# A change to a kernel

A Trainium2 kernel in raw Bass. Each change is traced through the code before it is run; then its result is given, and at the end why.

## The inputs

The reference program's inputs, by name, type and shape:

~~~text
x: float32 [128, 32, 128]
ctx_1024: float32 [128, 257, 128]
mask_BxSxS2_ik1: int32 [128, 32, 257]
L0_xattn_Wq: float32 [128, 128]
L0_xattn_bq: float32 [128]
L0_xattn_Wk: float32 [128, 128]
L0_xattn_bk: float32 [128]
L0_xattn_Wv: float32 [128, 128]
L0_xattn_bv: float32 [128]
L0_xattn_Wo: float32 [128, 128]
L0_xattn_bo: float32 [128]
L0_attn_w_q: float32 [128, 128]
L0_attn_w_k: float32 [128, 32]
L0_attn_w_v: float32 [128, 32]
L0_attn_w_o: float32 [128, 128]
L0_ffn_Wg: float32 [128, 8]
L0_ffn_W1: float32 [8, 128, 256]
L0_ffn_W2: float32 [8, 256, 128]
~~~

## The kernel

This version passes the check below. Parts that the changes do not touch are left out, as marked.

~~~python
from contextlib import ExitStack
import numpy as np
import concourse.bass as bass
from concourse import mybir
F32 = mybir.dt.float32
I32 = mybir.dt.int32
F32R = mybir.dt.float32r
BF16 = mybir.dt.bfloat16
ALU = mybir.AluOpType
ACT = mybir.ActivationFunctionType
AX_X = mybir.AxisListType.X
P = 128
HD = 8
NG = 4
SQ = 32
BT = P // SQ
BIG = float(2.0 ** 100)
EPS = 1e-5
def shape_constants(B, S):
    c = np.arange(P)
    one = np.float32
    out = {}
# ... lines 23 to 38 left out
_CONSTS = ["ident", "headmask", "rope", "same_expert", "earlier_tile", "rank", "head16", "same_query"]
def perceiver_block(nc, x, ctx_in, mask, Wq, bq, Wk, bk, Wv, bv, Wo, bo,
                    w_q, w_k, w_v, w_o, Wg, W1, W2,
                    c_ident, c_head, c_rope, c_same, c_earlier, c_rank, c_head16, c_query, out):
    NB, S, D = x.shape
    S2 = ctx_in.shape[1]
    T = NB * S
    NT = T // P
    KC = (S2 - 1) // P
    E, F = Wg.shape[1], W1.shape[2]
    FC = F // P
    CAP = max(1, T // E)
    assert (D, S, NB % BT, S2 - KC * P, E) == (P, SQ, 0, 1, 8)
    SCALE = 1.0 / float(np.sqrt(np.float32(HD)))
    HALVES = NT // 16
    NP = NB // 2
    KEYS = KC * P
    with ExitStack() as ctx:
        def sb(name, shape, dt=F32):
            return ctx.enter_context(nc.sbuf_tensor(name, shape, dt))
        def sem(name):
            return ctx.enter_context(nc.semaphore(name))
        banks01 = [ctx.enter_context(nc.psum_tensor(f"bank{i}", [P, 512], F32)) for i in range(2)]
        EB = ctx.enter_context(nc.psum_tensor("energy", [P, NG, 512], F32))
        banks67 = [ctx.enter_context(nc.psum_tensor(f"bank{i}", [P, 512], F32)) for i in (6, 7)]
        psum = [banks01[0][:, :], banks01[1][:, :]] + [EB[:, k, :] for k in range(NG)] \
# ... lines 65 to 69 left out
        earlier = sb("earlier", [P, P])
# ... lines 71 to 77 left out
        SEL_Q = sb("SEL_Q", [P, P], BF16)
        bias = sb("bias", [P, 3])
        brow = sb("brow", [1, P])
        BROW = sb("BROW", [P, P])
# ... lines 82 to 89 left out
        X = sb("X", [P, NT, P])
        QT = sb("QT", [P, T])
        OT = sb("OT", [P, T])
# ... lines 93 to 97 left out
        STAT = sb("STAT", [P, NT, BT, 2, NG])
        ML = sb("ML", [P, NT], I32)
        MLB = sb("MLB", [P, NT])
        VL = sb("VL", [P, P])
# ... lines 102 to 104 left out
        KB = sb("KB", [P, 4, BT, NG, SQ])
        VB = sb("VB", [P, 4, BT, NG, HD])
# ... lines 107 to 110 left out
        def sbc(name, shape, dt=F32):
            return cross.enter_context(nc.sbuf_tensor(name, shape, dt))
        KLT = sbc("KLT", [P, NB])
        KLB = sbc("KLB", [P, NB, 16])
        DIFF = sbc("DIFF", [P, 2, 4, NT, NG])
        MIN = sbc("MIN", [P, 4, NT, NG])
        TOTAL = sbc("TOTAL", [P, 4, NT, NG])
        COEF = sbc("COEF", [P, 2, NT, 4 * NG])
        VLT = sbc("VLT", [P, NT, P])
        OC = sbc("OC", [P, 2, BT * P])
        CX = sbc("CX", [P, 4, 2, KEYS // 32, 32])
        MK = sbc("MK", [P, 4, 2, KEYS], I32)
        MZ = sbc("MZ", [P, 4, 2, KEYS], BF16)
        CT = sbc("CT", [P, 2, 2 * KEYS])
        KS = sbc("KS", [P, 2, 2 * KEYS])
        VT = sbc("VT", [P, 4, 2 * KEYS])
        QB = sbc("QB", [P, 2, BT, 4, SQ])
        PR = sbc("PR", [P, BT, NG, KEYS])
        PT = sbc("PT", [P, 2, 2, NG, KEYS])
# ... lines 130 to 132 left out
        XH = sb("XH", [P, T], F32R)
        XL = sb("XL", [P, T], F32R)
        QKR = sb("QKR", [P, 4, 2, P])
        QD = sb("QD", [P, 4, BT, 4, SQ])
        SP = sb("SP", [P, 4, BT, P])
        TQ = sb("TQ", [P, 4, 4, P])
        SX = sb("SX", [P, 4, 16, SQ])
# ... lines 140 to 142 left out
        SO = sb("SO", [P, 4, P])
        w1_s = sb("w1_s", [P, E, F])
        w2_s = sb("w2_s", [P, E, FC, P])
        SPREAD = TQ
        RTO = xg
        OTP = SX
        ELAST = DIFF[:, 1, :, :, :]
        CLAST = xt[:, 0, :]
        CLT = xt[:, 1, :]
        v_last = nc.dram_tensor("v_last", (NB, P), F32, kind="Internal").ap()
        assert NB == P
        PRB = sb("PRB", [P, NT, E])
        rmx = sb("rmx", [P, NT])
        PRT = sb("PRT", [P, HALVES, P])
# ... lines 157 to 163 left out
        SEL = sb("SEL", [P, NT, E])
        KEY = sb("KEY", [P, NT, E])
        RT = sb("RT", [P, NT, E])
        any_ = sb("any_", [P, NT])
        GATE = sb("GATE", [P, NT, E])
        HT = [[TQ[:, FC * k + j, :, :].rearrange("p w c -> p (w c)") for j in range(FC)] for k in range(2)]
        LATE = 3
        KEPT = [[OT[:, e * 512:(e + 1) * 512] for e in range(E)],
                [(KB if e < 4 else QD)[:, e % 4, :, :, :].rearrange("p b h q -> p (b h q)") for e in range(E)],
                [(SX if e < 4 else SP)[:, e % 4, :, :].rearrange("p b k -> p (b k)") for e in range(E)]]
        NLX = 4
# ... lines 175 to 195 left out
        pe_v = sem("pe_v")
        pe_s = sem("pe_s")
        pe_t = sem("pe_t")
        ev_l = sem("ev_l")
        ev_k = sem("ev_k")
        ev_w = sem("ev_w")
        ev_t = sem("ev_t")
        ev_o = sem("ev_o")
        pe_o = sem("pe_o")
        pool_c = sem("pool_c")
        pool_o = sem("pool_o")
        pool_q = sem("pool_q")
        pool_m = sem("pool_m")
# ... lines 209 to 298 left out
        def wait_reuse(eng, s, v):
            if not (isinstance(v, int) and v <= 0):
                eng.wait_ge(s, v)
        def pair(i, r):
            return 4 * i + r, r % 4, 2 * i + r // 2
        def step_range(eng, step):
            for p in range(8):
                step(p // 4, p % 4)
            with eng.Fori(2, NP // 4 - 1) as i:
                for r in range(4):
                    step(i, r)
            for p in range(NP - 4, NP):
                step(p // 4, p % 4)
        def pipeline(eng, stages, n, width, lags):
            def step(t, j):
                for lag, body in stages:
                    if not isinstance(t, int) or 0 <= t - lag < n:
                        body(t - lag, (j - lag) % width)
            fill = width * ((lags + width - 1) // width + 1)
# ... lines 318 to 325 left out
        def mm(o, l, r, start=True, stop=True):
            return nc.tensor.matmul(o, l, r, start=start, stop=stop, skip_group_check=True)
        def tr(o, i, n=P):
            return nc.tensor.transpose(o, i, ident[0:n, 0:n])
# ... lines 330 to 333 left out
        N_Q = 16 * (len(small_q) + 3 + 1)
        N_X = 16 * len(small_x)
        N_S = 16 * (len(small_s) + 1 + NG)
        @block.sync
        def _(sp):
# ... lines 339 to 343 left out
            def load_pair(p, k, first):
                if not first:
                    sp.wait_ge(ev_l, p - 3)
                for e in range(2):
                    for b in range(4):
                        rows = slice(32 * b, 32 * b + 32)
                        sp.dma_start(CX[rows, k, e, :, :],
                                     ctx_in[bass.ds(2 * p + e, 1), 0:KEYS, rows]
                                     .rearrange("a (n j) i -> j (a n) i", j=32)).then_inc(ld_ctx[k], 16)
                if not first:
                    sp.wait_ge(pool_m, p - 3)
                for e in range(2):
# ... lines 356 to 368 left out
            for b in range(BT):
                sp.dma_start(VLT[b * SQ:(b + 1) * SQ, :, :],
                             v_last.rearrange("(i b a) c -> b a i c", b=BT, a=1)[b].broadcast_to([SQ, NT, P]))\
                    .then_inc(ld_vl, 16)
            with sp.Fori(1, NP // 4) as i:
                for k in range(4):
                    load_pair(i * 4 + k, k, False)
            sp.wait_ge(ev_o, NP)
            sp.dma_start(w1_s[:, :, :], W1.rearrange("e c f -> c e f")).then_inc(ld_ffn, 16)
            sp.dma_start(w2_s[:, :, :, :], W2.rearrange("e (j f) c -> f e j c", f=P)).then_inc(ld_ffn, 16)
            def store(g):
                sp.dma_start(out_tiles[:, bass.ds(g * 4, 4), :], X[:, bass.ds(g * 4, 4), :]).then_inc(st_out, 16)
# ... lines 381 to 388 left out
        def _(act):
            act.dma_start(CLAST, ctx_in[:, KC * P, :]).then_inc(ld_last, 16)
            for dst, src in small_q:
                act.dma_start(dst[:, :], src).then_inc(ld_q, 16)
            for j, bvec in enumerate((bq, bk, bv)):
                act.dma_start(bias[:, j:j + 1], bvec.rearrange("(c a) -> c a", a=1)).then_inc(ld_q, 16)
            act.dma_start(brow[:, :], bo.rearrange("(a c) -> a c", a=1)).then_inc(ld_q, 16)
            act.wait_ge(warm_ok, 1)
            GX = NT // NLX // 4
            def root(u, h):
                if u % GX == 0:
                    act.wait_ge(n0_std, u // GX + 1)
                    part = std[:, u * 4:(u + GX) * 4]
                    nc.scalar.activation(part, part, ACT.Sqrt).then_inc(n0_rstd, 1)
            def evac_x(u, h):
                act.wait_ge(n0_tr, u + 1)
                wait_reuse(act, n0_q, u - 1)
                nc.scalar.activation(xg[:, h, :], psum[h][:, :], ACT.Copy).then_inc(n0_xt, 1)
            def evac_q(u, h):
                act.wait_ge(n0_q, u + 1)
                nc.scalar.activation(QT[:, bass.ds(u * 512, 512)], psum[2 + h][:, :], ACT.Identity,
                                     bias=qbias[:, :], scale=-SCALE).then_inc(n0_qt, 1)
            for u in range(NT // 4 + 1):
                if u < NT // 4:
                    root(u, u % 2)
                    evac_x(u, u % 2)
                if u == 1:
                    act.wait_ge(n0_bias, 1)
                if u:
                    evac_q(u - 1, (u - 1) % 2)
            def evac_k(i, r):
                p, k, t = pair(i, r)
                act.wait_ge(pe_k, p + 1)
                wait_reuse(act, pe_s, p - 1)
                nc.scalar.activation(KS[:, k % 2, :], psum[0][:, :], ACT.Identity, bias=bias[:, 1:2])\
                    .then_inc(ev_k, 1)
            def evac_values(i, r):
                p, k, t = pair(i, r)
                act.wait_ge(pe_v, p + 1)
                wait_reuse(act, pe_o, 2 * p - 6)
                nc.scalar.activation(VT[:, k, :], psum[6], ACT.Copy).then_inc(ev_w, 1)
            def exponents(i, r, g):
                p, k, t = pair(i, r)
                act.wait_ge(dve_min, 4 * p + (g + 1))
                for e in range(2):
                    b = 2 * (k % 2) + e
                    nc.scalar.activation(PR[:, b, g, :], EB[:, g, e * KEYS:(e + 1) * KEYS], ACT.Exp,
                                         bias=STAT[:, bass.ds(t, 1), b, 1, g:g + 1].rearrange("p a g -> p (a g)"),
                                         scale=-1.0,
                                         accum_out=STAT[:, bass.ds(t, 1), b, 0, g:g + 1]
                                         .rearrange("p a g -> p (a g)")).then_inc(act_exp, 1)
            def evac_out(i, r):
                q, k, t = pair(i, r)
                act.wait_ge(pe_o, 2 * q + 2)
                if not (isinstance(q, int) and q < 4):
                    act.wait_ge(pool_o, t - 1)
                half = slice((k % 2) * 2 * P, (k % 2) * 2 * P + 2 * P)
                nc.scalar.activation(OC[:, (k // 2) % 2, half], psum[6][:, half], ACT.Copy).then_inc(ev_o, 1)
            def step(i, r):
                p, k, t = pair(i, r)
                start = isinstance(p, int)
                if not (start and not 1 <= p < NP - 1):
                    evac_k(i, r + 1)
                if not (start and p < 1):
                    evac_values(i, r)
                exponents(i, r, 0)
                exponents(i, r, 1)
                if not (start and p < 2):
                    evac_out(i, r - 2)
                exponents(i, r, 2)
                exponents(i, r, 3)
            nc.scalar.activation(warm[:, :], warm[:, :], ACT.Exp)
            evac_k(0, 0)
            evac_values(0, 0)
            evac_k(0, 1)
            act.wait_ge(vl_ok, 1)
            act.dma_start(v_last, VL[:, :]).then_inc(st_vl, 16)
            step_range(act, step)
            evac_out(NP // 4, -2)
            act.wait_ge(m_diff, 4)
            nc.scalar.activation(DIFF[:, :, :, :, :], DIFF[:, :, :, :, :], ACT.Exp).then_inc(m_exp, 1)
            evac_out(NP // 4, -1)
            def spread(u, j):
                if u % 2 == 0:
                    act.wait_ge(m_coef, u + 1)
                wait_reuse(act, pe_ra, u - 1)
                nc.scalar.activation(SPREAD[:, j, :, :].rearrange("p i (h d) -> p (i h) d", d=HD),
                                     COEF[:, 0, 4 * u:4 * u + 4, :].rearrange("p i (h a) -> p (i h) a", a=1)
                                     .broadcast_to([P, 64, HD]), ACT.Copy).then_inc(act_spread, 1)
            def evac_inverse(u, j):
                act.wait_ge(pe_ra, u + 1)
                wait_reuse(act, pool_t1, u - 1)
                nc.scalar.activation(RTO[:, j, :], psum[6 + j][:, :], ACT.Copy).then_inc(act_r, 1)
            for u in range(NT // 4 + 1):
                if u < NT // 4:
                    spread(u, u % 2)
                if u:
                    evac_inverse(u - 1, (u - 1) % 2)
            act.wait_ge(ld_ffn, 32)
            nc.scalar.activation(W1H[:, :, :], w1_s[:, :, :], ACT.Copy).then_inc(w1_h, 1)
            act.wait_ge(n1_std, 1)
            nc.scalar.activation(std[:, :], std[:, :], ACT.Sqrt).then_inc(n1_rstd, 1)
            nc.scalar.activation(warm[:, :], warm[:, :], ACT.Exp)
            def centre(t, j):
                wait_reuse(act, a_tr, t - 3)
                nc.scalar.activation(xn[:, 0, j, :], X[:, bass.ds(t, 1), :].rearrange("p a c -> p (a c)"), ACT.Identity,
                                     bias=shift[:, bass.ds(t, 1)], scale=rstd[:, bass.ds(t, 1)]).then_inc(a_xn, 1)
            def evac_xt(t, j):
                act.wait_ge(a_tr, t + 1)
                wait_reuse(act, a_v, t - 3)
                nc.scalar.activation(xt[:, j, :], psum[0][:, 0:P], ACT.Copy).then_inc(a_xt, 1)
            def exp_scores(t, j):
                act.wait_ge(a_sx, t + 1)
                nc.scalar.activation(SX[:, j, :, :], SX[:, j, :, :], ACT.Exp, scale=SCALE).then_inc(a_ex, 1)
            def evac_probs(t, j):
                act.wait_ge(a_pt, t + 1)
                wait_reuse(act, a_o, t - 3)
                nc.scalar.activation(SP[:, j, :, :].rearrange("p b k -> p (b k)"), psum[6][:, :],
                                     ACT.Copy).then_inc(a_sp, 1)
            def evac_o(t, j):
                act.wait_ge(a_o, t + 1)
                wait_reuse(act, a_wo, t - 3)
                nc.scalar.activation(SO[:, j, :], psum[7][:, 0:P], ACT.Copy).then_inc(a_so, 1)
            def own_values(t, j):
                act.wait_ge(a_v, t + 1)
                wait_reuse(act, a_o, t - 3)
                for g in range(NG):
                    rows = slice(g * 32, g * 32 + 32)
                    last = nc.scalar.activation(VB[rows, j, :, g, :],
                                                psum[1][rows, 0:P].rearrange("p (b k d) -> p b k d", b=BT, k=NG)
                                                [:, :, g, :], ACT.Copy)
                last.then_inc(a_vb, 1)
            def own_keys(t, j):
                act.wait_ge(a_qk, t + 1)
                wait_reuse(act, a_s, t - 3)
                for g in range(NG):
                    rows = slice(g * 32, g * 32 + 32)
                    last = nc.scalar.activation(KB[rows, j, :, g, :],
                                                QKR[rows, j, 1, :].rearrange("p (b k) -> p b k", b=BT), ACT.Copy)
                last.then_inc(a_kb, 1)
            act.wait_ge(zero_ok, 1)
# ... lines 530 to 535 left out
            def evac_router(u, h):
                act.wait_ge(r_tr, u + 1)
                wait_reuse(act, r_lg, u - 1)
                wait_reuse(act, r_xl, u - 1)
                nc.scalar.activation(xg[:, h, :], psum[h][:, :], ACT.Copy).then_inc(r_xt, 1)
                nc.scalar.activation(XH[:, bass.ds(u * 512, 512)], psum[h][:, :], ACT.Copy).then_inc(r_xh, 1)
            pipeline(act, [(0, evac_router)], NT // 4, 2, 2)
            act.wait_ge(t_act, 1)
            nc.scalar.activation(PRB[:, :, :], PRB[:, :, :], ACT.Exp).then_inc(t_exp, 1)
            nc.scalar.activation(warm[:, :], warm[:, :], ACT.Gelu)
            def gelu(i, e):
                u = i * E + e
                for j in range(FC):
                    act.wait_ge(f_h, u * FC + (j + 1))
                    if j == 0 and not (isinstance(u, int) and u < 2):
                        act.wait_ge(f_y, u - 1)
                    nc.scalar.activation(HT[e % 2][j], psum[2 * (e % 2) + j][:, :], ACT.Gelu)\
                        .then_inc(f_g, 1)
            def keep(i, e):
                act.wait_ge(f_y, i * E + e + 1)
                nc.scalar.activation(KEPT[i][e], psum[4 + e % 2][:, :], ACT.Copy).then_inc(f_keep, 1)
            for u in range(LATE * E):
                gelu(u // E, u % E)
# ... lines 559 to 565 left out
        def _(pool):
# ... lines 567 to 574 left out
            def queries_by_head(t, k, first):
                if not first:
                    pool.wait_ge(pe_s, 2 * t - 2)
                nc.gpsimd.tensor_tensor(
                    QB[:, k, :, :, :],
                    QT[:, bass.ds(t * P, P)].rearrange("p (b a q) -> p b a q", b=BT, a=1).broadcast_to([P, BT, 4, SQ]),
                    headmask[:, :].rearrange("p (a h c) -> p a h c", a=1, c=1).broadcast_to([P, BT, 4, SQ]),
                    ALU.mult).then_inc(pool_q, 1)
            def masked_keys(k):
                nc.gpsimd.tensor_scalar(MZ[:, k, :, :], MK[:, k, :, :], 0.0, None, ALU.is_equal).then_inc(pool_m, 1)
            def keep_own(t, k):
                pool.wait_ge(ev_o, 2 * t + 2)
                own = OC[:, k, :].rearrange("p (b h q) -> p b h q", b=BT, h=4)
                nc.gpsimd.tensor_tensor(
                    own, own, headmask[:, :].rearrange("p (a h c) -> p a h c", a=1, c=1).broadcast_to([P, BT, 4, SQ]),
                    ALU.mult).then_inc(pool_c, 1)
                pool.wait_ge(pool_c, 2 * t + 1)
                nc.gpsimd.tensor_tensor(own[:, :, 0:2], own[:, :, 0:2], own[:, :, 2:4], ALU.add).then_inc(pool_c, 1)
                pool.wait_ge(pool_c, 2 * t + 2)
                nc.gpsimd.tensor_tensor(OT[:, bass.ds(t * P, P)].rearrange("p (b q) -> p b q", b=BT),
                                        own[:, :, 0], own[:, :, 1], ALU.add).then_inc(pool_o, 1)
            def tile(i, h, first):
                t = 2 * i + h
                for e in range(2):
                    pool.wait_ge(ld_mask[2 * h + e], 32 * i + 32)
                queries_by_head(t, h, first)
                for e in range(2):
                    masked_keys(2 * h + e)
                if not (isinstance(t, int) and t < 3):
                    keep_own(t - 3, (h + 1) % 2)
            tile(0, 0, True)
# ... lines 606 to 624 left out
            def coefficients(c):
                cs = slice(8 * c, 8 * c + 8)
                pool.wait_ge(m_inv, c + 1)
                for w in range(2):
                    nc.gpsimd.tensor_tensor(COEF[:, w, cs, :].rearrange("p i (g k) -> p k i g", g=NG),
                                            DIFF[:, w, :, cs, :], TOTAL[:, :, cs, :], ALU.mult).then_inc(m_coef, 1)
            def last_values(u, j):
                if u % 2 == 0:
                    pool.wait_ge(m_coef, u + 2)
                wait_reuse(pool, pe_rb, u - 1)
                nc.gpsimd.tensor_tensor(SPREAD[:, 2 + j, :, :].rearrange("p i (h d) -> p (i h) d", d=HD),
                                        VLT[:, 4 * u:4 * u + 4, :].rearrange("p i (h d) -> p (i h) d", d=HD),
                                        COEF[:, 1, 4 * u:4 * u + 4, :].rearrange("p i (h a) -> p (i h) a", a=1)
                                        .broadcast_to([P, 64, HD]), ALU.mult).then_inc(pool_clv, 1)
            def weigh_out(u, j):
                pool.wait_ge(act_r, u + 1)
                wait_reuse(pool, dve_otn, u - 1)
                nc.gpsimd.tensor_tensor(OTP[:, j, :, :].rearrange("p n k -> p (n k)"), OT[:, u * 512:(u + 1) * 512],
                                        RTO[:, j, :], ALU.mult).then_inc(pool_t1, 1)
            pool.wait_ge(pool_o, NT)
            pool.wait_ge(ld_vl, 16 * BT)
            for u in range(NT // 4 + 1):
# ... lines 647 to 654 left out
            def rotate(t, j):
                pool.wait_ge(a_tq, 2 * t + 2)
                wait_reuse(pool, a_s, t - 3)
                nc.gpsimd.tensor_tensor(QKR[:, j, :, :], TQ[:, j, 0::2, :], TQ[:, j, 1::2, :], ALU.add)\
                    .then_inc(a_qk, 1)
            def spread_queries(t, j):
                pool.wait_ge(a_qk, t + 1)
                nc.gpsimd.tensor_tensor(
                    QD[:, j, :, :, :],
                    QKR[:, j, 0, :].rearrange("p (b a q) -> p b a q", b=BT, a=1).broadcast_to([P, BT, 4, SQ]),
                    headmask[:, :].rearrange("p (a h c) -> p a h c", a=1, c=1).broadcast_to([P, BT, 4, SQ]),
                    ALU.mult).then_inc(a_qd, 1)
            def normalise_probs(t, j):
                pool.wait_ge(a_inv, t + 1)
                nc.gpsimd.tensor_tensor(
                    SX[:, j, :, :], SX[:, j, :, :],
                    sinv[:, j, :].rearrange("p (n a) -> p n a", a=1).broadcast_to([P, 16, SQ]),
                    ALU.mult).then_inc(a_pn, 1)
            pipeline(pool, [(2, rotate), (4, normalise_probs), (2, spread_queries)], NT, 4, 6)
            def input_rest(u, h):
                pool.wait_ge(r_xh, u + 1)
                nc.gpsimd.tensor_tensor(XL[:, bass.ds(u * 512, 512)], xg[:, h, :],
                                        XH[:, bass.ds(u * 512, 512)], ALU.subtract).then_inc(r_xl, 1)
            pipeline(pool, [(0, input_rest)], NT // 4, 2, 2)
        @block.tensor
        def _(pe):
            pe.wait_ge(ld_q, N_Q)
            pe.wait_ge(ld_last, 16)
            tr(psum[6][:, 0:P], CLAST).then_inc(pe_clt, 1)
            mm(psum[4][0:1, 0:P], bias[:, 2:3], wo_s[:, :]).then_inc(brow_pe, 1)
            pe.wait_ge(ones_ok, 1)
            pe.wait_ge(brow_ok, 1)
            mm(psum[5][:, 0:P], ones1[0:1, :], brow[0:1, :]).then_inc(brow_all, 1)
            def turn_norm(u, h):
                wait_reuse(pe, n0_xt, u - 1)
                for j in range(4):
                    pe.wait_ge(n0_xn, 4 * u + (j + 1))
                    last = tr(psum[h][:, j * P:(j + 1) * P], xn[:, h, j, :])
                last.then_inc(n0_tr, 1)
            def queries(u, h):
                pe.wait_ge(n0_xt, u + 1)
                wait_reuse(pe, n0_qt, u - 1)
                mm(psum[2 + h][:, :], wq_s[:, :], xg[:, h, :]).then_inc(n0_q, 1)
            pipeline(pe, [(0, turn_norm), (1, queries)], NT // 4, 2, 2)
            def keys(i, r):
                p, k, t = pair(i, r)
                pe.wait_ge(ev_l, p + 1)
                wait_reuse(pe, ev_k, p)
                mm(psum[0], wk_s[:, :], CT[:, k % 2, :]).then_inc(pe_k, 1)
            def values(i, r):
                p, k, t = pair(i, r)
                pe.wait_ge(ev_l, p + 1)
                wait_reuse(pe, ev_o, p - 2)
                for c in range(2 * KC):
                    last = mm(psum[6][:, c * P:(c + 1) * P], CT[:, k % 2, c * P:(c + 1) * P], wv_s[:, :])
                last.then_inc(pe_v, 1)
            def energies(i, r):
                p, k, t = pair(i, r)
                pe.wait_ge(pool_m, p + 1)
                wait_reuse(pe, act_exp, 8 * p)
                for g in range(NG):
                    rows = slice(32 * g, 32 * g + 32)
                    mm(EB[:, g, :], SEL_Q[rows, :], MZ[rows, k, :, :].rearrange("p e k -> p (e k)"), stop=False)
                pe.wait_ge(ev_k, p + 1)
                if k % 2 == 0:
                    pe.wait_ge(pool_q, t + 1)
                for e in range(2):
                    for g in range(NG):
                        rows = slice(32 * g, 32 * g + 32)
                        cols = slice(e * KEYS, (e + 1) * KEYS)
                        last = mm(EB[:, g, cols],
                                  QB[rows, (k // 2) % 2, 2 * (k % 2) + e, :, :].rearrange("p h q -> p (h q)"),
                                  KS[rows, k % 2, cols], start=False)
                last.then_inc(pe_s, 1)
            def turn(i, r, c):
                p, k, t = pair(i, r)
                half, e = c % 2, c // 2
                b = 2 * (k % 2) + e
                pe.wait_ge(act_exp, 8 * p + (4 * half + e + 3))
                wait_reuse(pe, ev_t, 4 * p + (e + 1 if half else e - 1))
                for w in range(2):
                    for j in range(KC):
                        col = (w * KC + j) * P
                        last = tr(psum[1 if e else 7][:, col:col + P], PR[:, b, 2 * half + w, j * P:(j + 1) * P])
                last.then_inc(pe_t, 1)
            def attend(i, r):
                p, k, t = pair(i, r)
                pe.wait_ge(ev_t, 4 * p + 4)
                pe.wait_ge(ev_w, min(p + 3, NP) if isinstance(p, int) else p + 3)
                wait_reuse(pe, ev_o, p)
                for e in range(2):
                    b = 2 * (k % 2) + e
                    for j in range(KC):
                        for g in range(NG):
                            c = (e * KC + j) * P + 32 * g
                            last = mm(psum[6][32 * g:32 * g + 32, b * P:(b + 1) * P], VT[:, k, c:c + 32],
                                      PT[:, k % 2, e, g, j * P:(j + 1) * P], start=(j == 0), stop=(j == KC - 1))
                    last.then_inc(pe_o, 1)
            def last_energies():
                pe.wait_ge(klb_ok, 1)
                pe.wait_ge(ev_k, NP)
                for t in range(NT):
                    for b in range(BT):
                        n = t * BT + b
                        last = mm(psum[0][32 * b:32 * b + 32, 16 * t:16 * t + 16], QT[:, n * SQ:(n + 1) * SQ],
                                  KLB[:, n, :])
                last.then_inc(pe_el, 1)
            def step(i, r):
                p, k, t = pair(i, r)
                start = isinstance(p, int)
                if not (start and p >= NP):
                    energies(i, r)
                if not (start and not 1 <= p <= NP):
                    turn(i, r - 1, 1)
                    turn(i, r - 1, 3)
                if not (start and p < 2):
                    attend(i, r - 2)
                if not (start and p + 2 >= NP):
                    keys(i, r + 2)
                if not (start and p >= NP):
                    turn(i, r, 0)
                if not (start and p + 1 >= NP):
                    values(i, r + 1)
                if not (start and p >= NP):
                    turn(i, r, 2)
            pe.wait_ge(n0_qt, NT // 4)
            pe.wait_ge(brow_sp, 1)
            pe.wait_ge(sel_ok, 1)
            pe.wait_ge(ld_wx, N_X)
            pe.wait_ge(dve_clt, 1)
            mm(psum[4][:, 0:P], CLT, wv_s[:, :]).then_inc(pe_vl, 1)
            mm(psum[5][:, 0:P], wk_s[:, :], CLT).then_inc(pe_kl, 1)
            keys(0, 0)
            values(0, 0)
            keys(0, 1)
            pe.wait_ge(vl_ok, 1)
            pe.wait_ge(klt_ok, 1)
            step_range(pe, step)
            last_energies()
            step(NP // 4, 0)
            pe.wait_ge(act_exp, 4 * NB)
            for k in range(4):
                for b in range(BT):
                    last = mm(psum[2 + k][32 * b:32 * b + 32, 0:NT * 2 * NG],
                              ident[32 * k:32 * k + 32, 32 * k:32 * k + 32],
                              STAT[32 * k:32 * k + 32, :, b, :, :].rearrange("p i s g -> p i (s g)"))
            last.then_inc(pe_stat, 1)
            step(NP // 4, 1)
            def turn_inverse(u, j):
                pe.wait_ge(act_spread, u + 1)
                if u < 2:
                    pe.wait_ge(ev_o, NP)
                wait_reuse(pe, act_r, u - 1)
                for i in range(4):
                    last = tr(psum[6 + j][:, i * P:(i + 1) * P], SPREAD[:, j, i, :])
                last.then_inc(pe_ra, 1)
            def turn_last(u, j):
                pe.wait_ge(pool_clv, u + 1)
                if u < 2:
                    pe.wait_ge(ev_t, 4 * NP)
                wait_reuse(pe, dve_otn, u - 1)
                for i in range(4):
                    last = tr(psum[j][:, i * P:(i + 1) * P], SPREAD[:, 2 + j, i, :])
                last.then_inc(pe_rb, 1)
            def out_project(u, j):
                pe.wait_ge(dve_otn, u + 1)
                wait_reuse(pe, dve_x1, u - 1)
                for i in range(4):
                    last = mm(psum[2 + j][:, i * P:(i + 1) * P],
                              OTP[:, 2 + j, :, :].rearrange("p n k -> p (n k)")[:, i * P:(i + 1) * P], wo_s[:, :])
                last.then_inc(pe_x1, 1)
            for u in range(NT // 4 + 1):
                if u < NT // 4:
                    turn_inverse(u, u % 2)
# ... lines 829 to 834 left out
            def turn_x(t, j):
                pe.wait_ge(a_xn, t + 1)
                wait_reuse(pe, a_xt, t)
                tr(psum[0][:, 0:P], xn[:, 0, j, :]).then_inc(a_tr, 1)
            def project(t, j):
                pe.wait_ge(a_xt, t + 1)
                wait_reuse(pe, a_tq, 2 * t - 2)
                for w in range(4):
                    last = mm(psum[2 + j % 2][:, w * P:(w + 1) * P], wqk[:, w, :], xt[:, j, :])
                last.then_inc(a_p, 1)
            def self_values(t, j):
                wait_reuse(pe, a_vb, t)
                for b in range(BT):
                    for g in range(4):
                        last = mm(psum[1][32 * g:32 * g + 32, 32 * b:32 * b + 32],
                                  xt[:, j, b * SQ:(b + 1) * SQ], sw_v[:, :])
                last.then_inc(a_v, 1)
            def scores(t, j):
                pe.wait_ge(a_kb, t + 1)
                pe.wait_ge(a_qd, t + 1)
                wait_reuse(pe, a_sx, t - 1)
                for b in range(BT):
                    last = mm(psum[4 + j % 2][:, b * P:(b + 1) * P],
                              QD[:, j, b, :, :].rearrange("p h q -> p (h q)"),
                              KB[:, j, b, :, :].rearrange("p h q -> p (h q)"))
                last.then_inc(a_s, 1)
            def turn_probs(t, j):
                pe.wait_ge(a_pn, t + 1)
                wait_reuse(pe, a_sp, t)
                for b in range(BT):
                    last = tr(psum[6][:, b * P:(b + 1) * P],
                              SX[:, j, 4 * b:4 * b + 4, :].rearrange("p n k -> p (n k)"))
                last.then_inc(a_pt, 1)
            def weigh_values(t, j):
                pe.wait_ge(a_sp, t + 1)
                pe.wait_ge(a_vb, t + 1)
                wait_reuse(pe, a_x2, t)
                for b in range(BT):
                    for g in range(4):
                        last = mm(psum[7][32 * g:32 * g + 32, b * SQ:(b + 1) * SQ],
                                  VB[:, j, b, :, :].rearrange("p h d -> p (h d)"),
                                  SP[:, j, b, g * SQ:(g + 1) * SQ])
                last.then_inc(a_o, 1)
            def project_out(t, j):
                pe.wait_ge(a_so, t + 1)
                mm(psum[7][:, P:2 * P], SO[:, j, :], sw_o[:, :]).then_inc(a_wo, 1)
# ... lines 881 to 883 left out
            def turn_router(u, h):
                wait_reuse(pe, r_xh, u - 1)
                for j in range(4):
                    pe.wait_ge(r_xn, 4 * u + (j + 1))
                    last = tr(psum[h][:, j * P:(j + 1) * P], xn[:, h, j, :])
                last.then_inc(r_tr, 1)
            def logits(u, h):
                pe.wait_ge(r_xt, u + 1)
                wait_reuse(pe, r_cp, u - 1)
                for j in range(4):
                    last = mm(psum[2 + h][:, j * E:(j + 1) * E], xg[:, h, j * P:(j + 1) * P], wg_s[:, :])
                last.then_inc(r_lg, 1)
# ... lines 896 to 900 left out
            def hidden(i, e):
                u = i * E + e
                for j in range(FC):
                    if not (isinstance(u, int) and u < 2):
                        pe.wait_ge(f_g, (u - 2) * FC + (j + 1))
                    for k, (w_part, x_part) in enumerate(((W1H, XL), (W1L, XH), (W1H, XH))):
                        last = mm(psum[2 * (e % 2) + j][:, :], w_part[:, e, j * P:(j + 1) * P],
                                  x_part[:, bass.ds(i * 512, 512)], start=(k == 0), stop=(k == 2))
                    last.then_inc(f_h, 1)
            def expand(i, e):
                u = i * E + e
                pe.wait_ge(f_g, u * FC + FC)
                if not (isinstance(u, int) and u < 2):
                    if isinstance(u, int) and u - 2 < LATE * E:
                        pe.wait_ge(f_keep, u - 1)
                    else:
# ... lines 917 to 954 left out
            def group(i, more):
                hidden(i, 0)
                for e in range(E):
                    if e + 1 < E:
                        hidden(i, e + 1)
                    if more and e < more:
                        router_step(steps - more + e)
                    expand(i, e)
# ... lines 963 to 966 left out
        def _(dve):
            V = nc.vector
            chain = [0]
            def link(ins):
                chain[0] += 1
                ins.then_inc(dve_c, 1)
                dve.wait_ge(dve_c, chain[0])
            def moments_to_rstd(st_sem, rs_sem, count=1, tiles=slice(0, NT), done=None):
                me, mo = stats[:, tiles, 1], stats[:, tiles, 4]
                V.tensor_tensor(mv[:, tiles, 0], me, mo, ALU.add).then_inc(dve_c, 1)
# ... lines 977 to 987 left out
                link(V.reciprocal(rstd[:, tiles], std[:, tiles]))
                if done is not None:
                    V.scalar_tensor_tensor(shift[:, tiles], mv[:, tiles, 0], -1.0, rstd[:, tiles], ALU.mult, ALU.mult)\
                        .then_inc(done, 1)
            def normalise(dst, src, tile):
                return V.tensor_scalar(dst, src,
                                       mv[:, bass.ds(tile, 1), 0], rstd[:, bass.ds(tile, 1)],
                                       ALU.subtract, ALU.mult)
            link(V.memset(thr[:, :], 1 << bits[0]))
            TX = NT // NLX
            def norm_queries(u, h):
                wait_reuse(dve, n0_tr, u - 1)
                for j in range(4):
                    t = u * 4 + j
                    normalise(xn[:, h, j, :], X[:, t, :], t).then_inc(n0_xn, 1)
            for q in range(NLX):
                dve.wait_ge(ld_x[q], 16)
                with dve.Fori(q * TX // 4, (q + 1) * TX // 4) as i:
                    for j in range(4):
                        V.bn_stats(stats[:, bass.ds(i * 4 + j, 1), :].rearrange("p a s -> p (a s)"),
                                   X[:, bass.ds(i * 4 + j, 1), :].rearrange("p a c -> p (a c)"))\
                            .then_inc(dve_st1, 1)
                dve.wait_ge(dve_st1, (q + 1) * TX)
                moments_to_rstd(n0_std, n0_rstd, q + 1, slice(q * TX, (q + 1) * TX))
                if q == 1:
                    dve.wait_ge(brow_all, 1)
                    V.tensor_copy(BROW[:, :], psum[5][:, 0:P]).then_inc(brow_sp, 1)
                    dve.wait_ge(pe_clt, 1)
                    V.tensor_copy(CLT, psum[6][:, 0:P]).then_inc(dve_clt, 1)
                if q == 0:
                    dve.wait_ge(ld_q, N_Q)
                    V.tensor_scalar(qbias[:, :], bias[:, 0:1], -SCALE, None, ALU.mult).then_inc(n0_bias, 1)
                    dve.wait_ge(brow_pe, 1)
                    V.tensor_tensor(brow[:, :], brow[:, :], psum[4][0:1, 0:P], ALU.add).then_inc(brow_ok, 1)
                for u in range(q * TX // 4, (q + 1) * TX // 4):
                    norm_queries(u, u % 2)
            dve.wait_ge(ld_s, N_S)
            qv = sw_q[:, :].rearrange("p (h a f) -> p h a f", h=NG * 4, a=2)
            kv = sw_k[:, :].rearrange("p (k g a f) -> p k g a f", k=NG, g=1, a=2)
            for a in range(2):
                for w, s in ((0, a), (1, 1 - a)):
                    V.tensor_copy(wqk[:, w, :].rearrange("p (h a f) -> p h a f", h=NG * 4, a=2)[:, :, a, :],
                                  qv[:, :, s, :])
                    last = V.tensor_copy(
                        wqk[:, 2 + w, :].rearrange("p (k g a f) -> p k g a f", k=NG, g=4, a=2)[:, :, :, a, :],
                        kv[:, :, :, s, :].broadcast_to([P, NG, 4, 4]))
            last.then_inc(wqk_ok, 1)
            def key_minimum(i, r, g):
                p, k, t = pair(i, r)
                b = 2 * (k % 2)
                if g == 0:
                    dve.wait_ge(pe_s, p + 1)
                V.tensor_reduce(STAT[:, bass.ds(t, 1), b:b + 2, 1, g:g + 1].rearrange("p a b g -> p (a b g)"),
                                EB[:, g, :].rearrange("p (e k) -> p e k", e=2), AX_X, ALU.min).then_inc(dve_min, 1)
            def evac_turned(i, r, c):
                p, k, t = pair(i, r)
                half, e = c % 2, c // 2
                dve.wait_ge(pe_t, 4 * p + (3 + e if half else 1 + e))
                if not half:
                    wait_reuse(dve, pe_o, 2 * p - 2)
                V.tensor_copy(PT[:, k % 2, e, 2 * half:2 * half + 2, :].rearrange("p g k -> p (g k)"),
                              psum[1 if e else 7]).then_inc(ev_t, 1)
            def turn_context(i, r):
                p, k, t = pair(i, r)
                dve.wait_ge(ld_ctx[k], 128 * (i + r // 4) + 128)
                wait_reuse(dve, pe_v, p - 1)
                V.transpose(CT[:, k % 2, :], CX[:, k, :, :, :].rearrange("p e n i -> p (e n i)")).then_inc(ev_l, 1)
            def step(i, r):
                p, k, t = pair(i, r)
                start = isinstance(p, int)
                last = start and p >= NP
                later = not (start and p < 1)
                if not last:
                    key_minimum(i, r, 0)
                    key_minimum(i, r, 1)
                if later:
                    evac_turned(i, r - 1, 1)
                if not last:
                    key_minimum(i, r, 2)
                    key_minimum(i, r, 3)
                if later:
                    evac_turned(i, r - 1, 3)
                if not last:
                    evac_turned(i, r, 0)
                if not (start and p + 3 >= NP):
                    turn_context(i, r + 3)
                if not last:
                    evac_turned(i, r, 2)
            turn_context(0, 0)
            dve.wait_ge(pe_vl, 1)
            V.tensor_copy(VL[:, :], psum[4][:, 0:P]).then_inc(vl_ok, 1)
            dve.wait_ge(pe_kl, 1)
            V.tensor_scalar(KLT[:, :], psum[5][:, 0:P], bias[:, 1:2], None, ALU.add).then_inc(klt_ok, 1)
            turn_context(0, 1)
            turn_context(0, 2)
            step_range(dve, step)
            step(NP // 4, 0)
            dve.wait_ge(pe_el, 1)
            dve.wait_ge(mlb_ok, 1)
            stat = EB[:, :, 0:NT * 2 * NG].rearrange("p k (i s g) -> p k i s g", i=NT, s=2)
            for k in range(4):
                V.tensor_tensor(ELAST[:, k, :, :],
                                psum[0].rearrange("p (i g k) -> p k i g", i=NT, g=NG)[:, k],
                                MLB[:, :].rearrange("p (i a) -> p i a", a=1).broadcast_to([P, NT, NG]),
                                ALU.add).then_inc(dve_c, 1)
            chain[0] += 4
            dve.wait_ge(dve_c, chain[0])
            dve.wait_ge(pe_stat, 1)
            for k in range(4):
                V.tensor_tensor(MIN[:, k, :, :], stat[:, k, :, 1, :], ELAST[:, k, :, :], ALU.min).then_inc(dve_c, 1)
            chain[0] += 4
            dve.wait_ge(dve_c, chain[0])
            V.tensor_tensor(ELAST, MIN[:, :, :, :], ELAST, ALU.subtract)
            for k in range(4):
                last = V.tensor_tensor(DIFF[:, 0, k, :, :], MIN[:, k, :, :], stat[:, k, :, 1, :], ALU.subtract)
                last.then_inc(m_diff, 1)
            dve.wait_ge(m_exp, 1)
            for k in range(4):
                V.tensor_tensor(TOTAL[:, k, :, :], DIFF[:, 0, k, :, :], stat[:, k, :, 0, :], ALU.mult)\
                    .then_inc(dve_c, 1)
            chain[0] += 4
            dve.wait_ge(dve_c, chain[0])
            link(V.tensor_tensor(TOTAL[:, :, :, :], TOTAL[:, :, :, :], DIFF[:, 1, :, :, :], ALU.add))
            def invert(c):
                part = TOTAL[:, :, 8 * c:8 * c + 8, :]
                V.reciprocal(part, part).then_inc(m_inv, 1)
            dve.wait_ge(x_biased, 1)
            def add_last(u, j):
                dve.wait_ge(pool_t1, u + 1)
                dve.wait_ge(pe_rb, u + 1)
                wait_reuse(dve, pe_x1, u - 1)
                V.tensor_tensor(OTP[:, 2 + j, :, :].rearrange("p n k -> p (n k)"),
                                OTP[:, j, :, :].rearrange("p n k -> p (n k)"), psum[j], ALU.add).then_inc(dve_otn, 1)
            def cross_residual(u, j):
                dve.wait_ge(pe_x1, u + 1)
                xi = X[:, 4 * u:4 * u + 4, :].rearrange("p i c -> p (i c)")
                V.tensor_tensor(xi, xi, psum[2 + j], ALU.add).then_inc(dve_x1, 1)
            def cross_statistics(u):
                dve.wait_ge(dve_x1, u + 1)
                for t in range(4 * u, 4 * u + 4):
                    V.bn_stats(stats[:, t, :], X[:, t, :]).then_inc(dve_st1, 1)
            invert(0)
            invert(1)
            for u in range(NT // 4 + 1):
                if u < NT // 4:
                    add_last(u, u % 2)
                if u in (0, 1):
                    invert(2 + u)
                if u:
                    cross_residual(u - 1, (u - 1) % 2)
                    cross_statistics(u - 1)
            dve.wait_ge(dve_st1, 2 * NT)
            moments_to_rstd(n1_std, n1_rstd, done=n1_shift)
            def rotary(t, j):
                dve.wait_ge(a_p, t + 1)
                wait_reuse(dve, a_qk, t - 3)
                for w in range(2):
                    V.tensor_tensor(
                        TQ[:, j, w::2, :].rearrange("p w (b s) -> p w b s", b=BT),
                        psum[2 + j % 2][:, :].rearrange("p (w b s) -> p w b s", w=4, b=BT)[:, w::2],
                        rope[:, w, :].rearrange("p (c d s) -> p c d s", c=1, d=1)
                        .broadcast_to([P, 2, BT, SQ]), ALU.mult).then_inc(a_tq, 1)
            def shift_scores(t, j):
                dve.wait_ge(a_s, t + 1)
                V.tensor_reduce(smx[:, j, :], psum[4 + j % 2][:, :].rearrange("p (n k) -> p n k", n=16), AX_X,
                                ALU.max).then_inc(a_mx, 1)
                wait_reuse(dve, a_pt, t - 3)
                dve.wait_ge(a_mx, t + 1)
                V.tensor_tensor(SX[:, j, :, :], psum[4 + j % 2][:, :].rearrange("p (n k) -> p n k", n=16),
                                smx[:, j, :].rearrange("p (n a) -> p n a", a=1).broadcast_to([P, 16, SQ]),
                                ALU.subtract).then_inc(a_sx, 1)
            def sum_probs(t, j):
                dve.wait_ge(a_ex, t + 1)
                V.tensor_reduce(ssum[:, j, :], SX[:, j, :, :], AX_X, ALU.add).then_inc(a_sum, 1)
            def invert_sums(t, j):
                dve.wait_ge(a_sum, t + 1)
                V.reciprocal(sinv[:, j, :], ssum[:, j, :]).then_inc(a_inv, 1)
            def residual(t, j):
                dve.wait_ge(a_wo, t + 1)
                xi = X[:, bass.ds(t, 1), :].rearrange("p a c -> p (a c)")
                V.tensor_tensor(xi, xi, psum[7][:, P:2 * P], ALU.add).then_inc(a_x2, 1)
            def statistics(t, j):
                dve.wait_ge(a_x2, t + 1)
                V.bn_stats(stats[:, bass.ds(t, 1), :].rearrange("p a s -> p (a s)"),
                           X[:, bass.ds(t, 1), :].rearrange("p a c -> p (a c)")).then_inc(a_st, 1)
# ... lines 1173 to 1176 left out
            def norm_router(u, h):
                wait_reuse(dve, r_tr, u - 1)
                for j in range(4):
                    t = u * 4 + j
                    normalise(xn[:, h, j, :], X[:, bass.ds(t, 1), :].rearrange("p a c -> p (a c)"), t)\
                        .then_inc(r_xn, 1)
            def keep_logits(u, h):
                dve.wait_ge(r_lg, u + 1)
                V.tensor_copy(PRB[:, bass.ds(u * 4, 4), :].rearrange("p i e -> p (i e)"),
                              psum[2 + h][:, 0:4 * E]).then_inc(r_cp, 1)
            pipeline(dve, [(0, norm_router), (2, keep_logits)], NT // 4, 2, 2)
            dve.wait_ge(r_cp, NT // 4)
            def over_experts(v):
                return v.rearrange("p (i a) -> p i a", a=1).broadcast_to([P, NT, E])
# ... lines 1191 to 1198 left out
            def bit_next(bit):
                return (1 << bit) >> 1
# ... lines 1201 to 1249 left out
            def add(i, e, outputs, done):
                for t in range(4):
                    xi = X[:, bass.ds(i * 4 + t, 1), :].rearrange("p a c -> p (a c)")
                    V.scalar_tensor_tensor(xi, outputs[:, t * P:(t + 1) * P],
                                           GATE[:, bass.ds(i * 4 + t, 1), e], xi, ALU.mult, ALU.add)\
                        .then_inc(done, 1)
            def add_next(i, e):
                u = i * E + e
                dve.wait_ge(f_y, u + 1)
                if e:
                    dve.wait_ge(f_x, 4 * (u - LATE * E))
                add(i, e, psum[4 + e % 2], f_x)
# ... lines 1262 to 1271 left out
_INS = ["x", "ctx_1024", "mask_BxSxS2_ik1", "L0_xattn_Wq", "L0_xattn_bq", "L0_xattn_Wk", "L0_xattn_bk",
        "L0_xattn_Wv", "L0_xattn_bv", "L0_xattn_Wo", "L0_xattn_bo", "L0_attn_w_q", "L0_attn_w_k",
        "L0_attn_w_v", "L0_attn_w_o", "L0_ffn_Wg", "L0_ffn_W1", "L0_ffn_W2"]
def kernel(**inputs):
# ... lines 1276 to 1279 left out
    for name in _INS:
        a = np.ascontiguousarray(inputs[name])
        arrays["in_" + name] = a
        args.append(nc.dram_tensor("in_" + name, a.shape, mybir.dt.from_np(a.dtype), kind="ExternalInput").ap())
    B, S, D = inputs["x"].shape
    table = shape_constants(B, S)
    for name in _CONSTS:
        a = np.ascontiguousarray(table[name])
        arrays["const_" + name] = a
        args.append(nc.dram_tensor("const_" + name, a.shape, F32, kind="ExternalInput").ap())
    args.append(nc.dram_tensor("out", (B, S, D), F32, kind="ExternalOutput").ap())
# ... lines 1291 to 1294 left out
~~~

## The check

Each version is built for the chip and then run in the instruction-level simulator with its race detector on. The run must end, and the outputs must be finite and agree with the reference within bounds. A version can fail by a data race, a semaphore race, a deadlock, NaN or inf, wrong values, a read of memory that it has not written, or a refusal by the build. The simulator fills memory that was never written with NaN and refuses most reads of bytes that still belong to an earlier tile.

## Change 1, to the kernel above

~~~diff
--- before.py
+++ after.py
@@ -437,13 +437,6 @@
                                          scale=-1.0,
                                          accum_out=STAT[:, bass.ds(t, 1), b, 0, g:g + 1]
                                          .rearrange("p a g -> p (a g)")).then_inc(act_exp, 1)
-            def evac_out(i, r):
-                q, k, t = pair(i, r)
-                act.wait_ge(pe_o, 2 * q + 2)
-                if not (isinstance(q, int) and q < 4):
-                    act.wait_ge(pool_o, t - 1)
-                half = slice((k % 2) * 2 * P, (k % 2) * 2 * P + 2 * P)
-                nc.scalar.activation(OC[:, (k // 2) % 2, half], psum[6][:, half], ACT.Copy).then_inc(ev_o, 1)
             def step(i, r):
                 p, k, t = pair(i, r)
                 start = isinstance(p, int)
@@ -451,12 +444,8 @@
                     evac_k(i, r + 1)
                 if not (start and p < 1):
                     evac_values(i, r)
-                exponents(i, r, 0)
-                exponents(i, r, 1)
-                if not (start and p < 2):
-                    evac_out(i, r - 2)
-                exponents(i, r, 2)
-                exponents(i, r, 3)
+                for g in range(NG):
+                    exponents(i, r, g)
             nc.scalar.activation(warm[:, :], warm[:, :], ACT.Exp)
             evac_k(0, 0)
             evac_values(0, 0)
@@ -464,10 +453,8 @@
             act.wait_ge(vl_ok, 1)
             act.dma_start(v_last, VL[:, :]).then_inc(st_vl, 16)
             step_range(act, step)
-            evac_out(NP // 4, -2)
             act.wait_ge(m_diff, 4)
             nc.scalar.activation(DIFF[:, :, :, :, :], DIFF[:, :, :, :, :], ACT.Exp).then_inc(m_exp, 1)
-            evac_out(NP // 4, -1)
             def spread(u, j):
                 if u % 2 == 0:
                     act.wait_ge(m_coef, u + 1)
@@ -764,18 +751,17 @@
                 start = isinstance(p, int)
                 if not (start and p >= NP):
                     energies(i, r)
+                if not (start and p < 2):
+                    attend(i, r - 2)
                 if not (start and not 1 <= p <= NP):
                     turn(i, r - 1, 1)
                     turn(i, r - 1, 3)
-                if not (start and p < 2):
-                    attend(i, r - 2)
                 if not (start and p + 2 >= NP):
                     keys(i, r + 2)
-                if not (start and p >= NP):
-                    turn(i, r, 0)
                 if not (start and p + 1 >= NP):
                     values(i, r + 1)
                 if not (start and p >= NP):
+                    turn(i, r, 0)
                     turn(i, r, 2)
             pe.wait_ge(n0_qt, NT // 4)
             pe.wait_ge(brow_sp, 1)
@@ -1039,6 +1025,13 @@
                     dve.wait_ge(pe_s, p + 1)
                 V.tensor_reduce(STAT[:, bass.ds(t, 1), b:b + 2, 1, g:g + 1].rearrange("p a b g -> p (a b g)"),
                                 EB[:, g, :].rearrange("p (e k) -> p e k", e=2), AX_X, ALU.min).then_inc(dve_min, 1)
+            def evac_out(i, r):
+                q, k, t = pair(i, r)
+                dve.wait_ge(pe_o, 2 * q + 2)
+                if not (isinstance(q, int) and q < 4):
+                    dve.wait_ge(pool_o, t - 1)
+                half = slice((k % 2) * 2 * P, (k % 2) * 2 * P + 2 * P)
+                V.tensor_copy(OC[:, (k // 2) % 2, half], psum[6][:, half]).then_inc(ev_o, 1)
             def evac_turned(i, r, c):
                 p, k, t = pair(i, r)
                 half, e = c % 2, c // 2
@@ -1060,18 +1053,18 @@
                 if not last:
                     key_minimum(i, r, 0)
                     key_minimum(i, r, 1)
-                if later:
-                    evac_turned(i, r - 1, 1)
+                if not (start and p < 2):
+                    evac_out(i, r - 2)
                 if not last:
                     key_minimum(i, r, 2)
                     key_minimum(i, r, 3)
                 if later:
+                    evac_turned(i, r - 1, 1)
                     evac_turned(i, r - 1, 3)
-                if not last:
-                    evac_turned(i, r, 0)
                 if not (start and p + 3 >= NP):
                     turn_context(i, r + 3)
                 if not last:
+                    evac_turned(i, r, 0)
                     evac_turned(i, r, 2)
             turn_context(0, 0)
             dve.wait_ge(pe_vl, 1)
@@ -1101,6 +1094,7 @@
             for k in range(4):
                 last = V.tensor_tensor(DIFF[:, 0, k, :, :], MIN[:, k, :, :], stat[:, k, :, 1, :], ALU.subtract)
                 last.then_inc(m_diff, 1)
+            evac_out(NP // 4, -1)
             dve.wait_ge(m_exp, 1)
             for k in range(4):
                 V.tensor_tensor(TOTAL[:, k, :, :], DIFF[:, 0, k, :, :], stat[:, k, :, 0, :], ALU.mult)\
~~~

### Trace

1. The diff, in order.
 - ACT `evac_out` is removed. It read bank 6, wrote OC, waited `pe_o` and `pool_o`, and incremented `ev_o`.
 - ACT `step`: the call to `evac_out(i, r - 2)` goes, and four `exponents` calls become a loop over g. The two tail calls go as well.
 - PE `step`: `attend(r-2)` moves ahead of `turn(r-1,1)` and `turn(r-1,3)`. `turn(i, r, 0)` moves from before `values(i, r + 1)` to after it. Banks 1, 6, 7; semaphores `pe_t`, `pe_o`, `pe_v`.
 - DVE gets `evac_out` as a `tensor_copy` from bank 6 to OC, with the same waits and `ev_o`.
 - DVE `step`: `evac_out(r-2)` sits between the key minima; `evac_turned(r-1,1)` and `evac_turned(r,0)` each move later.
 - DVE tail: `evac_out(NP // 4, -1)` comes after the `m_diff` increments. The call for -2 is covered by `step(NP // 4, 0)`.

2. Sizes. NB = 128, SQ = 32, so T = 4096, NT = 32, NP = 64. A bank is 512 fp32 and `psum[0]` takes `2 * KEYS` columns, so KEYS = 256 and KC = 2. `values` fills all 512 columns of bank 6, and `attend` fills one 256-column half.

3. New DVE operand. `V.tensor_copy(OC[:, (k // 2) % 2, half], psum[6][:, half])` is fp32 from PSUM to SBUF with equal shapes. The Trainium skill's PSUM page lets VectorE read PSUM. The copy is legal.

4. Turn counts. PE still issues turns in the order (p,0), (p,2), (p,1), (p,3), giving `pe_t` 4p+1 to 4p+4. `evac_turned` waits `3 + e if half else 1 + e`, and DVE drains them in that same order, so `ev_t` 4p-1 still means bank 7 was drained for `turn(p,0)`, and 4p for bank 1. Both sides moved consistently.

5. Does the new DVE wait close a cycle? Middle trip p = 10: `evac_out(8)` waits `pe_o` 18, which is `attend(8)` in PE step 10, right after `energies(10)`.
 - `attend(8)` needs `ev_t` 36 (`evac_turned(8,3)`, DVE step 9), `ev_w` 11 (`evac_values(10)`, ahead of the exponents in ACT step 10) and `ev_o` 8 (`evac_out(7)`, DVE step 9).
 - `energies(10)` needs `act_exp` 80, fed by `key_minimum(9,3)`.
 - `evac_out(8)` has t = 4 and needs `pool_o` 3. That is `keep_own(2)` in Pool tile 5, which needs `pe_s` 8 and `ev_o` 6.
 - `turn_context(13)` needs `pe_v` 12, from `values(11)` in PE step 10, which waits `ev_o` 9, the copy DVE has already issued.
 Every edge points backwards, so there is no cycle in the steady state.

6. The last trip. At p = 64, DVE runs `evac_out(62)` and then `evac_turned(63,1)` and `evac_turned(63,3)`. PE runs `last_energies`, `attend(62)` and the two turns. `evac_out(63)` needs `pe_o` 128; `attend(63)` needs `ev_t` 256, `ev_w` 64 and `ev_o` 63, all produced before the tail copy. `pool_o` 31 comes from `keep_own(30)` or earlier work; the Pool tail is left out, and nothing is guessed about it. `turn_inverse` still waits `ev_o` NP before it writes bank 6.

7. Who else owned bank 6 ordering? For `values(p+1)` the bank must be free of two readers: `evac_out(p-2)` and `evac_values(p)`. The first is covered by `wait_reuse(pe, ev_o, p - 2)` inside `values`. The second has no wait on `ev_w` in `values`:
 `pe.wait_ge(ev_l, p + 1)` and `wait_reuse(pe, ev_o, p - 2)` are all it holds. The order must come from something earlier on PE.
 For p ≥ 2, `attend(p-2)` stands before `values(p+1)` and waits `ev_w` p+1. Those trips are ordered, the symbolic loop included.

8. First trips, where no attend runs. In PE step 0 the first bank 6 writer is `values(1)`, against `evac_values(0)`. Ahead of it, `keys(2)` waits `ev_k` 2, which is `evac_k(1)`. ACT's prologue runs `evac_k(0, 0)`, `evac_values(0, 0)`, `evac_k(0, 1)`, so `ev_k` 2 follows the read of bank 6. Step 0 is covered.

9. PE step 1. `attend` is skipped by `if not (start and p < 2)`. The question is whether `values(2)` can write bank 6 before `evac_values(1)` has read it. The new PE sequence and its waits:
 - `energies(1)`: `pool_m` 2, `act_exp` 8, `ev_k` 2. All come from ACT step 0 or before on the ACT side.
 - `turn(0,1)`, `turn(0,3)`: `act_exp` 7 and 8, `ev_t` 1 and 2. ACT step 0 again.
 - `keys(3)`: `ev_l` 4 and `ev_k` 3. `ev_l` 4 is `turn_context(3)` in DVE step 0. `ev_k` 3 is `evac_k(2)`.
 - `values(2)`: `ev_l` 3; `wait_reuse(pe, ev_o, 0)` emits nothing.
 ACT step 1 is `evac_k(i, r + 1)`, i.e. `evac_k(2)`, and only then `evac_values(1)`, which reads all of `psum[6]`. Thus `ev_k` 3 lies before the read. Unlike step 0, this wait does not cover it.

10. What closed it before the change? In the old order `turn(1,0)` stood ahead of `values(2)`. It waits `act_exp` 8·1 + 3 = 11, an exponent of pair 1, issued on ACT after `evac_values(1)`. The diff moves that turn behind `values`, and no other wait takes its place. The energies' `act_exp` 8 is pair 0 only.

11. Can DVE or Pool supply the missing edge? `ev_l` 4 depends on `pe_v` 2, which is PE's own `values(1)`. DVE has no wait on `ev_w` or on ACT in step 0. Pool's `pool_m` and `pool_q` follow masks and `pe_s`. None passes through `evac_values(1)`.

12. Does it happen in time as well as on paper? `evac_k(2)` increments `ev_k` to 3; after that ACT starts `evac_values(1)`, and PE, once past `keys(3)`'s waits, issues one matmul into bank 0 and then four into bank 6. Nothing orders the ACT read of 512 columns before them, whether or not they overlap in time. The PSUM page treats a TensorE write with a ScalarE read on one bank and quadrant as a collision with wrong data. The values of pair 1 in VT could also become pair 2's, but the unordered access is met first.

13. Remaining places, briefly. PR reuse: `exponents(p)` follows `dve_min` of pair p, and DVE step p-1 already waited for the turns of p-2. PT reuse: `wait_reuse(dve, pe_o, 2 * p - 2)` covers `attend(p-2)`. CT reuse: `pe_v` p+2 covers keys and values of p+1. OC is guarded by `pool_o` and `ev_o`, with one incrementing engine, so no semaphore race appears.

14. Weighing. The move of `evac_out` to DVE holds, and the steady state is ordered through `attend`'s `ev_w` wait. The single fault is in trip p = 1: PE `values(2)` writes bank 6 with nothing ordering it after ACT `evac_values(1)`. It is certain for a race detector. No deadlock precedes it. The forecast is a data race on PSUM bank 6.

Verdict before the run: it fails with a data race (chance of passing: 4 in 100).

### Result

The version failed with a data race.

~~~text
PsumBankConflict: PSUM bank conflict (core 0): PE WRITE(bank6) and the earlier Activation READ(bank6) both use PSUM bank 6, partitions 0-31, and nothing orders them: the earlier instruction is Activation instruction #44 and engine PE is only synchronized with Activation instructions through #43.
Prior Instruction I-482 : ACT Activation wait:S[pe_v]>=2 out=[dt.float32@VT_set+512:[[2048, 128], [1, 512]]] in=[dt.float32@bank6_set:[[512, 128], [1, 512]], 0, 1, 0] func=ActivationFunctionType.Copy  update:S[ev_w]++1
Current Instruction I-2732 :  PE Matmult wait:S[ev_l]>=3 out=[dt.float32@bank6_set:[[512, 128], [1, 128]]] in=[dt.float32@wv_s_set:[[128, 128], [1, 128]], dt.float32@CT_set:[[1024, 128], [1, 128]]] start_tensor_calc=True stop_tensor_calc=True tile_size=(128, 128) tile_position=(0, 0) 
~~~

## Trying a fix

Step 9 found it: Activation #44, waiting `pe_v` 2, is `evac_values(1)`; the PE matmul waiting `ev_l` 3 is `values(2)`. PE knows Activation only through #43, `evac_k(2)`. `values(p)` must itself wait `ev_w` p, covering every trip and leaving the moved turn in place.

~~~diff
--- before.py
+++ after.py
@@ -693,4 +693,5 @@
                 pe.wait_ge(ev_l, p + 1)
                 wait_reuse(pe, ev_o, p - 2)
+                wait_reuse(pe, ev_w, p)
                 for c in range(2 * KC):
                     last = mm(psum[6][:, c * P:(c + 1) * P], CT[:, k % 2, c * P:(c + 1) * P], wv_s[:, :])
~~~

The wait for `ev_w` 2 puts `values(2)` after the Activation read of bank 6. It closes no cycle: `evac_values(p - 1)` needs only `values(p - 1)`, `keys(p)`, `pe_s` p - 1 and older attends, all earlier on PE. Later trips already have this order through `attend`. The remaining risk is a second fault in the tail or in Pool's left-out lines; the printed order of OC, PT, PR, CT and the banks holds. Chance of passing: 90 in 100.

The patched version passed the check.

The run confirms the missing order; a chip run was not made. The patch cures the fault: it adds an order only where `values(2)` lacked one, keeps the change whole, and gives up only the faulty overlap. The forecast's "needs only" is false: ACT issues `exponents(p - 2, 3)` first, which waits `dve_min` 4p - 4 from DVE. That edge also points backwards. No other printed place needs mending.

## Why change 1 failed

The deciding rule, from the message and the Trainium skill's PSUM page, is that two engines on one bank and quadrant need an order. Before the change `turn(1, 0)` gave it, standing ahead of `values(2)` with its wait for `act_exp` 11. By that page an overlap on a chip raises `PSUM_COLLISION` and the reader mostly gets wrong data, so a chip is exposed too (not run).

The trace in hindsight. Step 9 decided it, with step 10 naming the lost protection.

Step 6 is false in taking `pool_o` 31, from `keep_own(30)`, as the count behind the tail copy. `evac_out(NP // 4, -1)` has t = 16·2 − 1 = 31 and waits `pool_o` t − 1 = 30, which is `keep_own(29)`. `evac_out(62)` waits the same count. The call `keep_own(29)` likely lies in the left-out Pool tail, since the printed `tile` reaches `keep_own(28)` at t = 31, so the end of the pipeline rested on unseen lines.

The patched version's pass agrees with steps 5 and 13, and with step 6 apart from that count, in the simulator. The run showed no second fault.

To carry over. When a wait-bearing block is moved behind another access on the same engine, list which conflicting accesses of other engines its wait had covered for that access. Do so separately for the first trips, where guarded stages are skipped and reuse waits for 0 are not emitted.
